# A change to a kernel

A Trainium2 kernel in raw Bass. Each change is traced through the code before it is run; then its result is given, and at the end why.

## The inputs

From the reference program:

~~~python
kernel_name = 'mk_adaln_ffn_d2_seqx_r4_dd6d52'
~~~

The reference program's inputs, by name, type and shape:

~~~text
x: float32 [128, 64, 1024]
cond_128: float32 [128, 128]
fside_S_0: float32 [64]
L0_cond_W0: float32 [128, 128]
L0_cond_b0: float32 [128]
L0_cond_W1: float32 [128, 128]
L0_cond_b1: float32 [128]
L0_cond_W2: float32 [128, 8]
L0_cond_b2: float32 [8]
L0_cond_weight: float32 [8, 64, 64, 1]
L0_cond_bias_k: float32 [8, 64]
L0_ffn_A: float32 [1024, 128]
L0_ffn_B: float32 [1024, 128]
L0_ffn_bias: float32 [1024]
L1_cond_weight: float32 [64, 16, 9]
L1_cond_c_weight: float32 [64, 128]
L1_ffn_W_up: float32 [1024, 1024]
L1_ffn_gate_w: float32 [4, 1024]
L1_ffn_expert_bias: float32 [4]
L1_ffn_lora_A: float32 [4, 8, 1024]
L1_ffn_lora_B: float32 [4, 1024, 8]
~~~

## The kernel

This version passes the check below. Parts that the changes do not touch are left out, as marked.

~~~python
import concourse.bass as bass
from concourse import mybir
from contextlib import ExitStack
NB = 128
C = 64
L = 1024
RK = 128
E = 4
R = 8
NG = 4
NS = 32
NT = 64
WC = 36 + L
CH = [(0, 292), (548, 512), (292, 256)]
OFF = [36, 0, 0]
# ... lines 16 to 21 stand in the diff
    ALU = mybir.AluOpType
    ACT = mybir.ActivationFunctionType
    AX = mybir.AxisListType
    agbD = nc.dram_tensor("agb_scratch", (NB, C), fp32, kind="Internal").ap()
    aggD = nc.dram_tensor("agg_scratch", (NB, C, C), fp32, kind="Internal").ap()
    ctx = ExitStack()
    with ctx:
        place = {"": (nc.sbuf_base + 31) // 32 * 32}
        def sb(name, shape, dt=fp32):
            size = 4
            for n in shape[1:]:
                size *= n
            place[name] = place[""]
            place[""] += (size + 31) // 32 * 32
            assert place[""] <= nc.sbuf_usable_end, (name, place[""], nc.sbuf_usable_end)
            return nc.alloc_sbuf_tensor_at(name, shape, dt, offset=place[name])
        def over(name, base, shape, start=0, dt=fp32):
            return nc.alloc_sbuf_tensor_at(name, shape, dt, offset=place[base] + 4 * start)
        Wh = sb("Wh", [128, 8, WC], f32r)
        Wl = sb("Wl", [128, 8, WC], f32r)
        Wr = over("Wr", "Wl", [128, 8, WC])
        Ah = sb("Ah", [128, 8, 128], f32r)
        Al = sb("Al", [128, 8, 128], f32r)
        Ar = over("Ar", "Al", [128, 8, 128])
        Bh = sb("Bh", [128, 8, RK], f32r)
        Bl = sb("Bl", [128, 8, RK], f32r)
        Br = over("Br", "Bl", [128, 8, RK])
# ... lines 49 to 66 stand in the diff
        u = sb("u", [128, 256])
        agb = sb("agb", [128, 256])
        v = over("v", "u", [128, 256])
# ... lines 70 to 74 left out
        Xd = over("Xd", "Xl", [128, 2, 3, 8, 64])
        Xh = sb("Xh", [128, 2, 3, 8, 64], f32r)
        yh = sb("yh", [128, YR, 8, 128], f32r)
        yl = sb("yl", [128, YR, 8, 128], f32r)
        yr = over("yr", "yl", [128, YR, 8, 128])
        osb = sb("osb", [128, 8, 128])
        zl = sb("zl", [128, E + E * R])
        lg = sb("lg", [128, E])
        mx = sb("mx", [128, 1])
# ... lines 84 to 91 stand in the diff
        pack = small[:, 0:402]
        condT = pack[:, 0:128]
        W0s = pack[:, 128:256]
# ... lines 95 to 106 left out
        ccs = small[:, 704:768]
        agbs = small[:, 768:832]
        ats = over("ats", "Xh", [128, 24], 1024)
        atsT = over("atsT", "Xh", [24, 128], 1056, f32r)
        wkr = over("wkr", "yh", [24, C * C + C])
# ... lines 112 to 118 stand in the diff
        def sem(name):
            return ctx.enter_context(nc.semaphore(name))
# ... lines 121 to 143 stand in the diff
            o = x1[:, (2 * s + i // 2) % XR]
            return o[:, 0:4, 1:129] if i % 2 == 0 else o[:, 4:8, 0:128]
        block = ctx.enter_context(nc.Block())
        @block.sync
        def _(sp):
            def load_xT(s):
                if s >= NS:
                    return
                if s > 0:
                    sp.wait_ge(p_u, s)
                sp.dma_start(xTr[:, :, :], xT[s]).then_inc(d_z, 16)
            def load_x(t):
                if t >= NT:
                    return
                if t >= XR:
                    sp.wait_ge(v_f, 3 * (t - XR) + 3)
# ... lines 160 to 181 left out
            def rx(s, q):
                if s >= NS:
                    return
                sp.wait_ge(v_x1, 4 * s + 2 * q + 2)
                if s > 0:
                    sp.wait_ge(v_xs, 2 * s + q)
                for g in range(2):
                    for b in range(4):
                        p0 = 64 * g + 16 * b
                        sp.dma_start(raw(s, q)[:, 4 * g + b, :], x1[p0:p0 + 16, (2 * s + q) % XR, :, :]).then_inc(d_rx[q], 16)
            def store(t):
                sp.wait_ge(v_f, 3 * t + 3)
                sp.dma_start(out[t], osb[:, :, :]).then_inc(d_st, 16)
            sp.dma_start(pack, mlp).then_inc(d_mlp, 16)
            sp.dma_start(wkr[:, :], wkx).then_inc(d_wk, 16)
            load_xT(0)
            sp.dma_start(Br[:, :, :], Bd).then_inc(d_b, 16)
            sp.dma_start(ccs, ccT).then_inc(d_cc, 16)
            sp.dma_start(fsB[:, :], fsX).then_inc(d_fs, 16)
            sp.dma_start(ebb[:, :], ebias.rearrange("(a n) -> a n", a=1).broadcast_to([128, E])).then_inc(d_eb, 16)
            sp.dma_start(Ar[:, :, :], Ad).then_inc(d_a, 16)
            sp.dma_start(Tr[:, :, 0:2, :], Td).then_inc(d_t, 16)
# ... lines 204 to 211 stand in the diff
            load_agb(1)
            rx(0, 0)
            rx(0, 1)
            load_xT(2)
            sp.wait_ge(d_gw, 16)
            sp.wait_ge(d_gg, 128)
# ... lines 218 to 223 left out
            rx(1, 0)
            rx(1, 1)
            for it in range(NS):
# ... lines 227 to 238 stand in the diff
            pool.memset(ident[:, :], 0.0).then_inc(g_con, 1)
            pool.memset(low[:, :], 1.0).then_inc(g_con, 1)
            pool.wait_ge(g_con, 1)
            pool.affine_select(out=ident[:, :], in_=ident[:, :], compare_op=ALU.not_equal,
                               fill=1.0, base=0, pattern=[[-1, 128]], channel_multiplier=1).then_inc(g_con, 1)
# ... lines 244 to 251 stand in the diff
            pool.tensor_copy(wkh[:, wkc(1)], wkr[:, wkc(1)]).then_inc(g_wk, 1)
# ... lines 253 to 263 stand in the diff
                return act.activation(dst, src, ACT.Copy)
            def txh(s):
                if s >= NS:
                    return
                act.wait_ge(d_z, 16 * (s + 1))
                copy(xTh[:, :, :], xTr[:, :, :]).then_inc(a_txh, 1)
            def ut(s):
                if s >= NS:
# ... lines 272 to 275 left out
                copy(u[:, :], F[4][:, 0:256]).then_inc(a_u, 1)
# ... lines 277 to 281 left out
            def vhi(s):
                if s >= NS:
                    return
                act.wait_ge(v_v, s + 1)
                copy(vh[:, :, :, :, :].rearrange("p q g b n -> p b (q g) n"),
                     v[:, :].rearrange("p (b g n) -> p b g n", b=4, g=4)).then_inc(a_vh, 1)
            def bias(s):
                if s >= NS:
                    return
                for i in range(4):
                    if s == 0 and i == 0:
                        act.wait_ge(d_bi, 16)
                    if s == 0:
                        if i == 0:
                            act.wait_ge(v_ag, 2)
                        else:
                            act.wait_ge(a_ag, i + 2)
                    if s == 1:
                        act.wait_ge(v_ty, i + 1)
                    if s == 2:
                        act.wait_ge(v_x1, 4 + i + 1)
                    if s > 2:
                        act.wait_ge(v_ty, 4 * (s - 2) + i + 1)
                    copy(F[i][:, :], biasb[:, 512 * (i % 2):512 * (i % 2) + 512]).then_inc(a_bi, 1)
            def xs(s, q):
                if s >= NS:
                    return
                act.wait_ge(v_d, 2 * s + q + 1)
                copy(Xh[:, q, 2], raw(s, q)[:, :, 1:128:2])
                copy(Xh[:, q, 0:2], Xd[:, q, 0:2]).then_inc(a_xs, 1)
            def pc(s, g):
                if s >= NS:
                    return
                act.wait_ge(p_p, 4 * s + g + 1)
                if s == 0:
                    act.wait_ge(v_x1, g + 1)
                elif s + 1 < NS:
# ... lines 319 to 326 stand in the diff
                t = 2 * s + q
                act.wait_ge(v_ty, 4 * s + 2 * q + 2)
# ... lines 329 to 341 stand in the diff
            act.activation(h2, F[4][:, 128:256], ACT.Gelu, bias=b1s).then_inc(a_mlp, 1)
            act.wait_ge(v_mlp, 2)
            act.activation(atn, att, ACT.Exp, bias=nmx, accum_out=ssum).then_inc(a_mlp, 1)
            act.wait_ge(d_wk, 16)
            copy(wkh[:, wkc(2)], wkr[:, wkc(2)]).then_inc(a_wk, 1)
            copy(wkh[:, wkc(3)], wkr[:, wkc(3)]).then_inc(a_wk, 1)
            act.wait_ge(d_b, 16)
            copy(Bh[:, :, :], Br[:, :, :]).then_inc(a_b, 1)
# ... lines 350 to 352 left out
            act.wait_ge(v_ag, 2)
            act.wait_ge(a_ag, 6)
            act.wait_ge(g_con, 6)
            for b in range(4):
                h, t = b % 2, b // 2
                act.dma_start(agg[64 * h:64 * h + 64, t, 64 * h:64 * h + 64],
                              stage[b:b + 1, :].rearrange("p (i o) -> p i o", i=C)).then_inc(d_gg, 16)
# ... lines 360 to 421 stand in the diff
                if s >= NS:
                    return
                dve.wait_ge(a_txh, s + 1)
                part = slice(4 * h, 4 * h + 4)
                dve.tensor_tensor(xTl[:, part, :], xTr[:, part, :], xTh[:, part, :].bitcast(fp32), ALU.subtract).then_inc(v_txl, 1)
            def vv(s):
                if s >= NS:
# ... lines 429 to 432 left out
                if s == 0:
                    dve.wait_ge(v_cs, 1)
# ... lines 435 to 446 left out
            def addx(s, i):
                if s >= NS:
                    return
                if i % 2 == 0:
                    t = 2 * s + i // 2
                    dve.wait_ge(d_x[t % XR], 16 * (t // XR + 1))
                dve.wait_ge(p_o, 4 * s + i + 1)
                dst = x1_half(s, i)
                dve.tensor_tensor(dst, F[i][:, :].rearrange("p (c a) -> p c a", c=4), dst, ALU.add).then_inc(v_x1, 1)
            def xd(s, q):
                if s >= NS:
                    return
                dve.wait_ge(d_rx[q], 128 * (s + 1))
                if s > 0:
                    dve.wait_ge(p_c, 4 * (s - 1) + 2 * q + 2)
                x_ = raw(s, q)
                dve.tensor_tensor(Xd[:, q, 0], x_[:, :, 0:128:2], x_[:, :, 1:128:2], ALU.subtract)
                dve.tensor_tensor(Xd[:, q, 1], x_[:, :, 2:129:2], x_[:, :, 1:128:2], ALU.subtract).then_inc(v_d, 1)
            def xs(s, q):
                if s >= NS:
                    return
                dve.wait_ge(a_xs, 2 * s + q + 1)
                dve.tensor_tensor(Xl[:, q, 2], raw(s, q)[:, :, 1:128:2], Xh[:, q, 2].bitcast(fp32), ALU.subtract)
                dve.tensor_tensor(Xl[:, q, 0:2], Xd[:, q, 0:2], Xh[:, q, 0:2].bitcast(fp32), ALU.subtract).then_inc(v_xs, 1)
            def ty(s, g):
                if s >= NS:
                    return
                t = 2 * s + g // 2
                if g % 2 == 0 and t >= YR:
                    dve.wait_ge(p_cc, 3 * (t - YR) + 3)
                dve.wait_ge(p_c, 4 * s + g + 1)
                dve.transpose(yr[:, t % YR].rearrange("p (k r) (g b n) -> p g b k r n", r=2, g=2, b=4)[:, g % 2],
                              F[g][:, :].rearrange("p (b i) -> p b i", i=32)).then_inc(v_ty, 1)
            def ys(s, q):
                if s >= NS:
                    return
                t = 2 * s + q
                dve.wait_ge(a_yh, t + 1)
                dve.tensor_tensor(yl[:, t % YR], yr[:, t % YR], yh[:, t % YR].bitcast(fp32), ALU.subtract).then_inc(v_yl, 1)
# ... lines 486 to 496 stand in the diff
                dve.reduce_max(mx[:, :], lg[:, :], AX.X).then_inc(v_z, 1)
                dve.wait_ge(v_z, 8 * t + 3)
                dve.scalar_tensor_tensor(out=sc[:, :], in0=lg[:, :], scalar=mx[:, 0:1], in1=wts[:, :],
                                         op0=ALU.is_equal, op1=ALU.mult).then_inc(v_z, 1)
                dve.wait_ge(v_z, 8 * t + 4)
                dve.reduce_max(m2[:, :], sc[:, :], AX.X).then_inc(v_z, 1)
                dve.wait_ge(v_z, 8 * t + 5)
                dve.scalar_tensor_tensor(out=zm[:, :].rearrange("p (e r) -> p e r", e=E),
                                         in0=sc[:, :].unsqueeze(2).broadcast_to([128, E, R]), scalar=m2[:, 0:1],
# ... lines 506 to 511 stand in the diff
            def f(t, c):
                lo, hi = SL[c]
                xs_ = x1[:, t % XR, lo:hi, 1:129] if c != 1 else x1[:, t % XR, lo:hi, 0:128]
                if c == 0 and t > 0:
                    dve.wait_ge(d_st, 16 * t)
                dve.wait_ge(p_dl, 3 * t + c + 1)
                dve.tensor_tensor(osb[:, lo:hi, :], O[c][:, OFF[c]:CH[c][1]].rearrange("p (c a) -> p c a", c=hi - lo), xs_,
                                  ALU.add).then_inc(v_f, 1)
# ... lines 520 to 528 stand in the diff
            dve.tensor_reduce(nmx, att, AX.X, ALU.max, negate=True).then_inc(v_mlp, 1)
            dve.wait_ge(a_mlp, 3)
            dve.reciprocal(rs, ssum).then_inc(v_mlp, 1)
            dve.wait_ge(v_mlp, 3)
            dve.tensor_scalar(att, atn, rs, None, ALU.mult).then_inc(v_mlp, 1)
            dve.wait_ge(v_mlp, 4)
            dve.tensor_copy(ats[:, 16:24].bitcast(f32r), att).then_inc(v_mlp, 1)
            dve.wait_ge(v_mlp, 5)
            dve.tensor_tensor(ats[:, 8:16].bitcast(f32r), ats[:, 16:24], att, ALU.subtract).then_inc(v_mlp, 1)
            dve.tensor_scalar(ats[:, 0:8].bitcast(f32r), ats[:, 16:24], -1.0, None, ALU.mult).then_inc(v_mlp, 1)
            dve.wait_ge(g_con, 5)
            for j in range(4):
                if j < 2:
                    dve.wait_ge(g_wk, j + 1)
                else:
                    dve.wait_ge(a_wk, j - 1)
                dve.scalar_tensor_tensor(out=wks[:, wkc(j)], in0=wkr[:, wkc(j)], scalar=low[0:24, 0:1], in1=wkh[:, wkc(j)].bitcast(fp32),
                                         op0=ALU.mult, op1=ALU.subtract).then_inc(v_wk, 1)
                if j == 0:
                    dve.wait_ge(p_mlp, 4)
                    dve.tensor_copy(atsT[:, :], O[0][0:24, 0:128]).then_inc(v_mlp, 1)
            evac(1)
            dve.wait_ge(a_b, 1)
            dve.tensor_tensor(Bl[:, :, :], Br[:, :, :], Bh[:, :, :].bitcast(fp32), ALU.subtract).then_inc(v_b, 1)
            evac(3)
            txl(0, 0)
            txl(0, 1)
            dve.wait_ge(p_agb, 2)
            dve.tensor_copy(agbs, O[1][:, 0:64]).then_inc(v_agb, 1)
# ... lines 558 to 651 stand in the diff
                if s >= NS:
                    return
                pe.wait_ge(v_txl, 2 * s + 2)
                if s == 0:
                    pe.wait_ge(v_b, 1)
                    pe.wait_ge(v_agb, 2)
                else:
                    pe.wait_ge(v_v, s)
                if s > 1:
                    pe.wait_ge(a_pc, 4 * (s - 1))
                for c in range(8):
                    pe.matmul(F[4][:, 0:256], Bh[:, c, :], xTh[:, c, :], start=c == 0, stop=False)
                    pe.matmul(F[4][:, 0:256], Bh[:, c, :], xTl[:, c, :], start=False, stop=False)
                    last = pe.matmul(F[4][:, 0:256], Bl[:, c, :], xTh[:, c, :], start=False, stop=c == 7)
                last.then_inc(p_u, 1)
# ... lines 667 to 679 left out
            def unit_o(s, i):
                if s >= NS:
                    return
                q, h = i // 2, i % 2
                if i == 0:
                    pe.wait_ge(v_vl, s + 1)
                if s == 0 and i == 0:
                    pe.wait_ge(v_a, 1)
                pe.wait_ge(a_bi, 4 * s + i + 1)
                for n_, (w, m) in enumerate(((vh, Ah), (vh, Al), (vl, Ah))):
                    last = pe.matmul(F[i][:, :], w[:, q].rearrange("p g b n -> p (g b n)"),
                                     m[:, 4 * h:4 * h + 4, :].rearrange("p c a -> p (c a)"), start=False, stop=n_ == 2,
                                     skip_group_check=True)
                last.then_inc(p_o, 1)
            def unit_p(s, g):
                if s >= NS:
                    return
                if g % 2 == 0:
# ... lines 698 to 704 stand in the diff
                elif g > 1:
                    pe.wait_ge(a_pc, g - 1)
                b0 = 4 * (g % 2)
                for n_, (w, m) in enumerate(((Th, Xh), (Tl, Xh), (Th, Xl))):
                    last = pe.matmul(pbank(s, g)[:, 0:256], w[:, g, 2, :], m[:, g // 2, 2, b0:b0 + 4, :].rearrange("p b i -> p (b i)"),
                                     start=n_ == 0, stop=n_ == 2)
                last.then_inc(p_p, 1)
            def unit_c(s, g):
                if s >= NS:
                    return
                pe.wait_ge(a_pc, 4 * s + g + 1)
                b0 = 4 * (g % 2)
                dst = F[g][:, :].rearrange("p (b e i) -> p e b i", b=4, e=2)
                for e in range(2):
                    for n_, (w, m) in enumerate(((Th, Xh), (Tl, Xh), (Th, Xl))):
                        last = pe.matmul(dst[:, e], w[:, g, e, :], m[:, g // 2, e, b0:b0 + 4, :],
                                         start=False, stop=n_ == 2, skip_group_check=True)
                last.then_inc(p_c, 1)
            def step_c(t, c, k):
# ... lines 724 to 731 stand in the diff
                    pe.wait_ge(a_zt, t + 1)
                for n_, (w, m) in enumerate(((yh, Wh), (yh, Wl), (yl, Wh))):
                    last = pe.matmul(O[c][:, 0:w_], w[:, t % YR, k, :], m[:, k, c0:c0 + w_],
                                     start=k == 0 and n_ == 0, stop=k == 7 and n_ == 2)
                if k == 7:
                    last.then_inc(p_cc, 1)
            def unit_zt(t):
                pe.wait_ge(v_z, 8 * t + 8)
# ... lines 740 to 753 stand in the diff
                pe.wait_ge(v_wk, c // 2 + 1)
                if c == 0:
                    pe.wait_ge(v_mlp, 8)
# ... lines 757 to 770 stand in the diff
            pe.matmul(F[4][:, 128:256], W1s, h1, start=True, stop=True).then_inc(p_mlp, 1)
            pe.wait_ge(a_mlp, 2)
            pe.matmul(F[4][:, 384:392], h2, W2s, start=True, stop=True).then_inc(p_mlp, 1)
            pe.wait_ge(g_con, 3)
            pe.wait_ge(v_mlp, 7)
            pe.transpose(O[0][0:24, 0:128], ats[:, :], ident[:, :]).then_inc(p_mlp, 1)
            for c in range(8):
                agg_(c)
            pe.wait_ge(v_ag, 1)
            pe.matmul(O[1][:, 0:64], atsT[:, :], wks[:, 4096:4160], start=True, stop=True).then_inc(p_agb, 1)
            for b in range(4):
                last = pe.matmul(F[4][:, 256 + 64 * b:320 + 64 * b], atsT[:, b:b + 1].broadcast_to([24, 128]), wks[:, 4096:4160],
                                 start=True, stop=True)
            last.then_inc(p_agb, 1)
            pe.wait_ge(a_ag, 2)
            pe.wait_ge(v_b, 1)
# ... lines 787 to 830 stand in the diff
                    if n % 24 == 14:
                        unit_dl(t, 0)
                    if n % 24 == 15:
# ... lines 834 to 845 stand in the diff
def laid_out(np, x, cond, fside, W0, b0, W1, b1, W2, b2, wk, bias_k, A, B, fbias, cw, ccw, Wup, gate, ebias, loA, loB):
    pos = np.array([[8 * a + (r + 4) % 8 for a in range(128)] for r in range(8)])
    row = np.array([[8 * (2 * (32 * (k // 2 % 2) + p % 32) + k // 4) + 2 * (p // 32) + k % 2 for k in range(8)] for p in range(128)])
    xT = x.reshape(NS, 256, 8, 128).transpose(0, 3, 2, 1)
    xt = x.reshape(NS, 4, 2, 2, 16, L).transpose(0, 2, 3, 1, 4, 5).reshape(NT, 128, L)[:, :, pos]
    xP = np.zeros((NT, 128, 8, 129), np.float32)
    xP[:, :, 0:4, 1:129] = xt[:, :, 0:4]
    xP[:, :, 4:8, 0:128] = xt[:, :, 4:8]
    biasP = fbias[pos.reshape(-1)]
    condT = cond.T
    mlp = np.concatenate([condT, W0, W1, W2, np.broadcast_to(b2[None, :], (128, 8)), b0[:, None], b1[:, None]], axis=1)
    wkx = np.concatenate([wk.reshape(8, C, C).transpose(0, 2, 1).reshape(8, C * C), bias_k], axis=1)
# ... lines 858 to 864 stand in the diff
            for blk in range(2):
                k = 8 * blk + r - o
                if 0 <= k <= 8:
                    Td[:, r, :, blk, o, :] = cw[:, :, k].reshape(NG, 16, 16).transpose(2, 0, 1)
    Td = Td.reshape(128, NG, 2, 128)
    cols = np.concatenate([gate, loA.reshape(E * R, L), Wup[pos.reshape(-1)]], axis=0)
    Wd = cols.T[row]
    Ld = loB[:, pos.reshape(-1), :].transpose(0, 2, 1).reshape(E * R, L)
# ... lines 873 to 891 left out
~~~

## The check

Each version is built for the chip and then run in the instruction-level simulator with its race detector on. The run must end, and the outputs must be finite and agree with the reference within bounds. A version can fail by a data race, a semaphore race, a deadlock, NaN or inf, wrong values, a read of memory that it has not written, or a refusal by the build. The simulator fills memory that was never written with NaN and refuses most reads of bytes that still belong to an earlier tile. The race detector takes semaphore waits and drains, with what follows from them, as order. Queue order serves between TensorE's matmuls and transposes, except in the row-tile case below; on another engine it does not order a compute instruction's write after an earlier compute instruction's read, whatever the distance. It also counts as data races, when nothing orders them, two engines on one PSUM bank and 32-partition quadrant, reads included; two matmuls from different row tiles of one tiling mode into one bank and quadrant; and two Pool instructions in which different Q7 cores both read or both write the same 16 partitions, the cores being counted from each operand's start partition. A wait on an engine's compute instruction covers its earlier compute instructions. Most reads of SBUF or PSUM bytes last written under another tensor's name are refused, padding included.

## Change 1, to the kernel above

~~~diff
--- before.py
+++ after.py
@@ -16,6 +16,7 @@
 SL = [(0, 2), (4, 8), (2, 4)]
 XR = 6
 YR = 3
+WP = [(0, 0, 4), (0, 4, 8), (1, 0, 4), (1, 4, 8), (2, 0, 4), (2, 4, 8)]
 def adaln_ffn(nc, xT, xP, mlp, wkx, Bd, Ad, biasP, ccT, fsX, Td, Wd, Ld, ebias, out):
     fp32 = mybir.dt.float32
     f32r = mybir.dt.float32r
@@ -49,18 +50,16 @@
         Th = sb("Th", [128, NG, 3, 128], f32r)
         Tl = sb("Tl", [128, NG, 3, 128], f32r)
         Tr = over("Tr", "Tl", [128, NG, 3, 128])
-        Ls = sb("Ls", [99, L], f32r)
+        Ls = sb("Ls", [96, L], f32r)
         biasb = sb("biasb", [128, L])
         ident = sb("ident", [128, 128])
         agg = sb("agg", [128, 2, 128])
-        cbn = sb("cbn", [128, NS, 2])
-        cb3 = sb("cb3", [128, NT, 3])
-        gsB = sb("gsB", [128, 36])
+        cbX = sb("cbX", [128, NG, NB])
         csB = sb("csB", [128, 1])
-        fsB = sb("fsB", [128, 2])
+        fsB = sb("fsB", [128, NG])
         ebb = sb("ebb", [128, E])
         wts = sb("wts", [128, E])
-        low = sb("low", [128, 2])
+        low = sb("low", [128, 1])
         xTh = sb("xTh", [128, 8, 256], f32r)
         xTl = sb("xTl", [128, 8, 256], f32r)
         xTr = over("xTr", "xTl", [128, 8, 256])
@@ -84,8 +83,8 @@
         sc = sb("sc", [128, E])
         m2 = sb("m2", [128, 1])
         zm = sb("zm", [128, E * R])
-        zs = sb("zs", [128, 99])
-        zst = sb("zst", [99, 128], f32r)
+        zs = sb("zs", [128, 96])
+        zst = sb("zst", [96, 128], f32r)
         O = [ctx.enter_context(nc.psum_tensor(f"O{i}", [128, 512], fp32)) for i in range(3)]
         F = [ctx.enter_context(nc.psum_tensor(f"F{i}", [128, 512], fp32)) for i in range(5)]
         small = over("small", "Xh", [128, 1024])
@@ -112,7 +111,7 @@
         wks = over("wks", "yh", [24, C * C + C], 0, f32r)
         wkh = over("wkh", "Wh", [24, C * C + C], 4 * WC, f32r)
         stage = over("stage", "x1", [128, C * C], 2 * 8 * 129)
-        ccX = over("ccX", "yl", [128, 2, 4, 2, 4, 16], 1088)
+        ccX = over("ccX", "yl", [128, NG, 8, 16], 1088)
         onesr = over("onesr", "yl", [128, 128], 2112, f32r)
         Lr = over("Lr", "Xh", [96, L], 1536)
         Xr2 = over("Xr2", "yl", [128, 8, 129], 2240)
@@ -121,23 +120,23 @@
         g_con, g_wk, g_cc = (sem(n) for n in ("g_con", "g_wk", "g_cc"))
         d_mlp, d_wk, d_b, d_a, d_bi, d_cc, d_fs, d_t, d_l, d_eb = (
             sem(n) for n in ("d_mlp", "d_wk", "d_b", "d_a", "d_bi", "d_cc", "d_fs", "d_t", "d_l", "d_eb"))
-        d_w = [sem(f"d_w{k}") for k in range(8)]
+        d_w = [sem(f"d_w{k}") for k in range(6)]
         d_z, d_abw, d_gw, d_ag, d_gg, d_st = (
             sem(n) for n in ("d_z", "d_abw", "d_gw", "d_ag", "d_gg", "d_st"))
         d_x = [sem(f"d_x{j}") for j in range(XR)]
         d_rx = [sem(f"d_rx{q}") for q in range(2)]
-        p_mlp, p_ag, p_agb, p_cb, p_ws = (sem(n) for n in ("p_mlp", "p_ag", "p_agb", "p_cb", "p_ws"))
+        p_mlp, p_ag, p_agb, p_cs, p_cb = (sem(n) for n in ("p_mlp", "p_ag", "p_agb", "p_cs", "p_cb"))
         p_u, p_tu, p_v, p_o, p_p, p_c, p_cc, p_zt, p_dl = (sem(n) for n in ("p_u", "p_tu", "p_v", "p_o", "p_p", "p_c", "p_cc", "p_zt", "p_dl"))
-        a_mlp, a_wk, a_b, a_ag, a_a, a_t, a_l, a_w, a_ws = (sem(n) for n in ("a_mlp", "a_wk", "a_b", "a_ag", "a_a", "a_t", "a_l", "a_w", "a_ws"))
+        a_mlp, a_wk, a_b, a_ag, a_a, a_t, a_l, a_w = (sem(n) for n in ("a_mlp", "a_wk", "a_b", "a_ag", "a_a", "a_t", "a_l", "a_w"))
         a_txh, a_u, a_tu, a_vh, a_xs, a_bi, a_pc, a_yh, a_zt = (sem(n) for n in ("a_txh", "a_u", "a_tu", "a_vh", "a_xs", "a_bi", "a_pc", "a_yh", "a_zt"))
-        v_mlp, v_wk, v_ag, v_agb, v_b, v_cs, v_a, v_t, v_cb, v_l, v_w, v_ws = (
-            sem(n) for n in ("v_mlp", "v_wk", "v_ag", "v_agb", "v_b", "v_cs", "v_a", "v_t", "v_cb", "v_l", "v_w", "v_ws"))
+        v_mlp, v_wk, v_ag, v_agb, v_b, v_cs, v_a, v_t, v_cb, v_l, v_w = (
+            sem(n) for n in ("v_mlp", "v_wk", "v_ag", "v_agb", "v_b", "v_cs", "v_a", "v_t", "v_cb", "v_l", "v_w"))
         v_txl, v_v, v_vl, v_x1, v_d, v_xs, v_ty, v_yl, v_z, v_f = (sem(n) for n in ("v_txl", "v_v", "v_vl", "v_x1", "v_d", "v_xs", "v_ty", "v_yl", "v_z", "v_f"))
         AGB = (O[0], O[1], O[2], F[0], F[1], F[2], F[3], O[0])
         def wkc(j):
             return slice(1024 * j, 1024 * j + (1024 if j < 3 else 1088))
         def pbank(s, g):
-            return O[1] if s == 0 and g % 2 == 1 else F[4]
+            return O[1 + g % 2] if s == 0 else F[4]
         def raw(s, q):
             return Xr2 if s == 0 and q == 1 else Xr
         def x1_half(s, i):
@@ -204,8 +203,9 @@
             sp.dma_start(biasb[:, :], biasP.rearrange("(o n) -> o n", o=1).broadcast_to([128, L])).then_inc(d_bi, 16)
             load_x(0)
             load_x(1)
-            for k in range(8):
-                sp.dma_start(Wr[:, k, :], Wd[:, k, :]).then_inc(d_w[k], 16)
+            for j, (c, k0, k1) in enumerate(WP):
+                c0, w_ = CH[c]
+                sp.dma_start(Wr[:, k0:k1, c0:c0 + w_], Wd[:, k0:k1, c0:c0 + w_]).then_inc(d_w[j], 16)
             sp.dma_start(Lr[:, :], Ld).then_inc(d_l, 16)
             load_xT(1)
             load_agg(1)
@@ -227,12 +227,15 @@
                 load_xT(it + 3)
                 load_agg(it + 3)
                 load_agb(it + 3)
-                rx(it + 2, 0)
+                if it > 0:
+                    rx(it + 2, 0)
                 store(2 * it)
                 load_x(2 * it + 6)
-                rx(it + 2, 1)
+                rx(it + 2, 1 if it > 0 else 0)
                 store(2 * it + 1)
                 load_x(2 * it + 7)
+                if it == 0:
+                    rx(2, 1)
             sp.wait_ge(d_st, 16 * NT)
         @block.gpsimd
         def _(pool):
@@ -244,8 +247,6 @@
             pool.wait_ge(g_con, 2)
             pool.affine_select(out=low[:, 0:1], in_=low[:, 0:1], compare_op=ALU.is_ge, fill=0.0, base=-16,
                                pattern=[[0, 1]], channel_multiplier=1).then_inc(g_con, 1)
-            pool.affine_select(out=low[:, 1:2], in_=low[:, 1:2], compare_op=ALU.is_ge, fill=0.0, base=-98,
-                               pattern=[[0, 1]], channel_multiplier=1).then_inc(g_con, 1)
             pool.memset(agg[:, :, :], 0.0).then_inc(g_con, 1)
             pool.wait_ge(d_wk, 16)
             pool.tensor_copy(wkh[:, wkc(0)], wkr[:, wkc(0)]).then_inc(g_wk, 1)
@@ -253,11 +254,8 @@
             pool.memset(onesr[:, :].bitcast(fp32), 1.0).then_inc(g_con, 1)
             for i in range(E):
                 pool.memset(wts[:, i:i + 1], float(E - i)).then_inc(g_con, 1)
-            pool.memset(ccX[:, :, :, :, :, :], 0.0).then_inc(g_cc, 1)
             pool.wait_ge(d_cc, 16)
-            pool.wait_ge(g_cc, 1)
-            for b in range(4):
-                pool.tensor_copy(ccX[:, :, b, :, b, :], ccs.rearrange("p (q g n) -> p q g n", q=2, g=2)).then_inc(g_cc, 1)
+            pool.tensor_copy(ccX[:, :, :, :], ccs.rearrange("p (g c) -> p g c", g=NG).unsqueeze(2).broadcast_to([128, NG, 8, 16])).then_inc(g_cc, 1)
         @block.scalar
         def _(act):
             def copy(dst, src):
@@ -319,8 +317,13 @@
                     act.wait_ge(v_x1, 4 * (s + 1) + g + 1)
                 else:
                     act.wait_ge(v_ty, 4 * (s - 1) + g + 1)
-                copy(F[g][:, :].rearrange("p (b e i) -> p b e i", b=4, e=2),
-                     pbank(s, g)[:, 0:256].rearrange("p (b i) -> p b i", b=4).unsqueeze(2).broadcast_to([128, 4, 2, 64])).then_inc(a_pc, 1)
+                if s == 0 and g == 0:
+                    act.wait_ge(v_cb, 4)
+                for b in range(4):
+                    last = act.activation(F[g][:, 128 * b:128 * b + 128].rearrange("p (e i) -> p e i", e=2),
+                                          pbank(s, g)[:, 64 * b:64 * b + 64].unsqueeze(1).broadcast_to([128, 2, 64]),
+                                          ACT.Identity, bias=cbX[:, g, 4 * s + b:4 * s + b + 1])
+                last.then_inc(a_pc, 1)
             def ys(s, q):
                 if s >= NS:
                     return
@@ -329,13 +332,15 @@
                 copy(yh[:, t % YR], yr[:, t % YR]).then_inc(a_yh, 1)
             def zt(t):
                 act.wait_ge(p_zt, t + 1)
-                copy(zst[:, :], O[2][0:99, 0:128]).then_inc(a_zt, 1)
+                copy(zst[:, :], O[2][0:96, 0:128]).then_inc(a_zt, 1)
             def evac(c):
                 act.wait_ge(p_ag, c + 1)
                 copy(stage[:, 512 * c:512 * c + 512], AGB[c][:, :]).then_inc(a_ag, 1)
-            def w(k):
-                act.wait_ge(d_w[k], 16)
-                copy(Wh[:, k, :], Wr[:, k, :]).then_inc(a_w, 1)
+            def w(j):
+                c, k0, k1 = WP[j]
+                c0, w_ = CH[c]
+                act.wait_ge(d_w[j], 16)
+                copy(Wh[:, k0:k1, c0:c0 + w_], Wr[:, k0:k1, c0:c0 + w_]).then_inc(a_w, 1)
             act.wait_ge(p_mlp, 1)
             act.activation(h1, F[4][:, 0:128], ACT.Gelu, bias=b0s).then_inc(a_mlp, 1)
             act.wait_ge(p_mlp, 2)
@@ -360,62 +365,74 @@
             act.wait_ge(d_a, 16)
             copy(Ah[:, :, :], Ar[:, :, :]).then_inc(a_a, 1)
             bias(0)
+            w(0)
             ut(0)
             act.wait_ge(v_agb, 1)
             act.dma_start(agbD, agbs).then_inc(d_abw, 16)
             tuu(0)
-            w(0)
+            act.wait_ge(v_wk, 4)
+            w(1)
             vhi(0)
             act.dma_start(aggD.rearrange("n i o -> n (i o)"), stage[:, :]).then_inc(d_gw, 16)
             act.wait_ge(v_t, 1)
             copy(Th[:, :, :, :], Tr[:, :, :, :]).then_inc(a_t, 1)
-            for k in range(1, 4):
-                w(k)
-            act.wait_ge(v_wk, 4)
-            w(4)
-            w(5)
             txh(1)
-            w(6)
-            w(7)
-            act.wait_ge(d_l, 16)
-            copy(Ls[0:96, :], Lr[:, :]).then_inc(a_l, 1)
-            act.wait_ge(p_cb, 2)
+            w(2)
+            w(3)
+            act.wait_ge(p_cb, 1)
             act.wait_ge(d_abw, 16)
             xs(0, 0)
             ut(1)
             tuu(1)
             vhi(1)
-            act.wait_ge(v_l, 1)
-            xs(0, 1)
-            for c in range(3):
-                act.wait_ge(p_ws, c + 1)
-                copy(Ls[96:99, 128 * SL[c][0]:128 * SL[c][1]], O[c][96:99, OFF[c]:CH[c][1]]).then_inc(a_ws, 1)
             pc(0, 0)
             pc(0, 1)
+            xs(0, 1)
+            ys(0, 0)
             pc(0, 2)
-            ys(0, 0)
             pc(0, 3)
             txh(2)
+            bias(1)
+            act.wait_ge(d_l, 16)
+            copy(Ls[:, :], Lr[:, :]).then_inc(a_l, 1)
+            w(4)
+            w(5)
             ys(0, 1)
-            bias(1)
-            xs(1, 0)
             bias(2)
             for it in range(NS):
                 ut(it + 2)
                 tuu(it + 2)
-                vhi(it + 2)
-                xs(it + 1, 1)
-                zt(2 * it)
+                if it == 0:
+                    zt(0)
+                    vhi(2)
+                    xs(1, 0)
+                else:
+                    vhi(it + 2)
+                    if it > 1:
+                        xs(it + 1, 1)
+                    zt(2 * it)
+                    if it == 1:
+                        xs(2, 1)
                 txh(it + 3)
                 pc(it + 1, 0)
                 pc(it + 1, 1)
-                pc(it + 1, 2)
-                ys(it + 1, 0)
-                pc(it + 1, 3)
-                xs(it + 2, 0)
-                ys(it + 1, 1)
-                zt(2 * it + 1)
-                bias(it + 3)
+                if it == 0:
+                    ys(1, 0)
+                    xs(1, 1)
+                    zt(1)
+                    pc(1, 2)
+                    pc(1, 3)
+                    ys(1, 1)
+                    bias(3)
+                    xs(2, 0)
+                else:
+                    pc(it + 1, 2)
+                    ys(it + 1, 0)
+                    pc(it + 1, 3)
+                    xs(it + 2, 0)
+                    ys(it + 1, 1)
+                    zt(2 * it + 1)
+                    bias(it + 3)
         @block.vector
         def _(dve):
             def txl(s, h):
@@ -486,11 +503,7 @@
             def zc(t):
                 zz = zs[:, 0:96].rearrange("p (t n) -> p t n", t=3)
                 dve.wait_ge(p_cc, 3 * t + 1)
-                dve.scalar_tensor_tensor(out=zl[:, :], in0=gsB[:, :], scalar=cbn[:, t // 2, t % 2:t % 2 + 1], in1=O[0][:, 0:36],
-                                         op0=ALU.mult, op1=ALU.add).then_inc(v_z, 1)
-                if t > 0:
-                    dve.wait_ge(p_zt, t)
-                dve.tensor_copy(zs[:, 96:99].bitcast(f32r), cb3[:, t, :])
+                dve.tensor_copy(zl[:, :], O[0][:, 0:36]).then_inc(v_z, 1)
                 dve.wait_ge(v_z, 8 * t + 1)
                 dve.tensor_tensor(lg[:, :], zl[:, 0:4], ebb[:, :], ALU.add).then_inc(v_z, 1)
                 dve.wait_ge(v_z, 8 * t + 2)
@@ -506,6 +519,8 @@
                                          in1=zl[:, E:E + E * R].rearrange("p (e r) -> p e r", e=E),
                                          op0=ALU.is_equal, op1=ALU.mult).then_inc(v_z, 1)
                 dve.wait_ge(v_z, 8 * t + 6)
+                if t > 0:
+                    dve.wait_ge(p_zt, t)
                 dve.tensor_copy(zz[:, 0::2, :].bitcast(f32r), zm[:, :].unsqueeze(1).broadcast_to([128, 2, 32])).then_inc(v_z, 1)
                 dve.wait_ge(v_z, 8 * t + 7)
                 dve.tensor_tensor(zz[:, 1, :].bitcast(f32r), zm[:, :], zz[:, 0, :], ALU.subtract).then_inc(v_z, 1)
@@ -520,9 +535,12 @@
             def evac(c):
                 dve.wait_ge(p_ag, c + 1)
                 dve.tensor_copy(stage[:, 512 * c:512 * c + 512], AGB[c][:, :]).then_inc(v_ag, 1)
-            def w(k):
-                dve.wait_ge(a_w, k + 1)
-                dve.tensor_tensor(Wl[:, k, :], Wr[:, k, :], Wh[:, k, :].bitcast(fp32), ALU.subtract).then_inc(v_w, 1)
+            def w(j):
+                c, k0, k1 = WP[j]
+                c0, w_ = CH[c]
+                dve.wait_ge(a_w, j + 1)
+                dve.tensor_tensor(Wl[:, k0:k1, c0:c0 + w_], Wr[:, k0:k1, c0:c0 + w_],
+                                  Wh[:, k0:k1, c0:c0 + w_].bitcast(fp32), ALU.subtract).then_inc(v_w, 1)
             dve.wait_ge(p_mlp, 3)
             dve.tensor_tensor(att, F[4][:, 384:392], b2s, ALU.add).then_inc(v_mlp, 1)
             dve.wait_ge(v_mlp, 1)
@@ -558,94 +576,112 @@
             dve.tensor_copy(agb[:, :], F[4][:, 256:512]).then_inc(v_agb, 1)
             dve.wait_ge(d_t, 16)
             dve.tensor_tensor(Tr[:, :, 2, :], Tr[:, :, 0, :], Tr[:, :, 1, :], ALU.add).then_inc(v_t, 1)
-            dve.wait_ge(d_fs, 16)
-            dve.wait_ge(p_cb, 2)
+            dve.wait_ge(p_cs, 1)
             dve.tensor_copy(csB[:, :], O[2][:, 64:65]).then_inc(v_cs, 1)
-            for q in range(2):
-                dve.tensor_scalar(cbn[:, :, q], O[2][:, 32 * q:32 * q + 32], fsB[:, q:q + 1], None, ALU.add).then_inc(v_cb, 1)
             dve.wait_ge(a_a, 1)
             dve.tensor_tensor(Al[:, :, :], Ar[:, :, :], Ah[:, :, :].bitcast(fp32), ALU.subtract).then_inc(v_a, 1)
-            cbf = cbn[:, :, :].rearrange("p s q -> p (s q)")
-            dve.wait_ge(v_cb, 2)
-            dve.tensor_copy(cb3[:, :, 2].bitcast(f32r), cbf).then_inc(v_cb, 1)
             w(0)
             vv(0)
-            dve.wait_ge(v_cb, 3)
-            dve.tensor_tensor(cb3[:, :, 1].bitcast(f32r), cb3[:, :, 2], cbf, ALU.subtract).then_inc(v_cb, 1)
-            dve.tensor_scalar(cb3[:, :, 0].bitcast(f32r), cb3[:, :, 2], -1.0, None, ALU.mult).then_inc(v_cb, 1)
             vlo(0)
+            w(1)
+            addx(0, 0)
+            addx(0, 1)
+            dve.wait_ge(d_fs, 16)
+            dve.wait_ge(p_cb, 1)
+            for g in range(NG):
+                dve.tensor_scalar(cbX[:, g, :], O[0][:, 128 * g:128 * g + 128], fsB[:, g:g + 1], None, ALU.add).then_inc(v_cb, 1)
+            addx(0, 2)
+            addx(0, 3)
             dve.wait_ge(a_t, 1)
             dve.tensor_tensor(Tl[:, :, :, :], Tr[:, :, :, :], Th[:, :, :, :].bitcast(fp32), ALU.subtract).then_inc(v_t, 1)
-            addx(0, 0)
-            addx(0, 1)
-            w(1)
-            addx(0, 2)
-            addx(0, 3)
-            w(2)
-            w(3)
-            w(4)
-            w(5)
             txl(1, 0)
             txl(1, 1)
-            w(6)
-            w(7)
+            w(2)
             xd(0, 0)
-            dve.wait_ge(a_l, 1)
-            dve.tensor_tensor(Ls[64:96, :], Lr[64:96, :], Ls[64:96, :].bitcast(fp32), ALU.subtract).then_inc(v_l, 1)
             xs(0, 0)
             vv(1)
             vlo(1)
             xd(0, 1)
-            xs(0, 1)
-            dve.wait_ge(a_ws, 1)
-            dve.tensor_copy(gsB[:, :], O[0][:, 0:36]).then_inc(v_ws, 1)
-            for c in range(3):
-                lo, hi = 128 * SL[c][0], 128 * SL[c][1]
-                dve.wait_ge(a_ws, c + 1)
-                dve.scalar_tensor_tensor(out=Ls[96:99, lo:hi], in0=O[c][96:99, OFF[c]:CH[c][1]], scalar=low[96:99, 1:2],
-                                         in1=Ls[96:99, lo:hi].bitcast(fp32), op0=ALU.mult, op1=ALU.subtract).then_inc(v_ws, 1)
             ty(0, 0)
             ty(0, 1)
             ys(0, 0)
+            xs(0, 1)
+            w(3)
             ty(0, 2)
             ty(0, 3)
+            for i in range(4):
+                addx(1, i)
             txl(2, 0)
             txl(2, 1)
-            ys(0, 1)
-            for i in range(4):
-                addx(1, i)
-            xd(1, 0)
-            xs(1, 0)
             dve.wait_ge(d_eb, 16)
-            dve.wait_ge(v_cb, 5)
             for it in range(NS):
                 t = 2 * it
-                xd(it + 1, 1)
+                if it > 1:
+                    xd(it + 1, 1)
                 zc(t)
+                if it == 0:
+                    dve.wait_ge(a_l, 1)
+                    dve.tensor_tensor(Ls[64:96, :], Lr[64:96, :], Ls[64:96, :].bitcast(fp32), ALU.subtract).then_inc(v_l, 1)
+                    w(4)
                 vv(it + 2)
                 vlo(it + 2)
-                xs(it + 1, 1)
-                addx(it + 2, 0)
-                addx(it + 2, 1)
-                f(t, 0)
-                addx(it + 2, 2)
-                addx(it + 2, 3)
-                f(t, 1)
-                txl(it + 3, 0)
-                ty(it + 1, 0)
-                ty(it + 1, 1)
-                txl(it + 3, 1)
-                f(t, 2)
-                xd(it + 2, 0)
-                ys(it + 1, 0)
-                ty(it + 1, 2)
-                ty(it + 1, 3)
-                zc(t + 1)
-                xs(it + 2, 0)
-                ys(it + 1, 1)
-                f(t + 1, 0)
-                f(t + 1, 1)
-                f(t + 1, 2)
+                if it == 0:
+                    w(5)
+                    ys(0, 1)
+                    xd(1, 0)
+                    f(0, 0)
+                    addx(2, 0)
+                    addx(2, 1)
+                    xs(1, 0)
+                    addx(2, 2)
+                    addx(2, 3)
+                    f(0, 1)
+                if it == 1:
+                    xd(2, 1)
+                    xs(2, 1)
+                if it > 1:
+                    xs(it + 1, 1)
+                if it > 0:
+                    addx(it + 2, 0)
+                    addx(it + 2, 1)
+                    f(t, 0)
+                    addx(it + 2, 2)
+                    addx(it + 2, 3)
+                    f(t, 1)
+                if it == 0:
+                    txl(3, 0)
+                    txl(3, 1)
+                    f(0, 2)
+                    ty(1, 0)
+                    ty(1, 1)
+                    ys(1, 0)
+                    xd(1, 1)
+                    zc(1)
+                    xs(1, 1)
+                    f(1, 0)
+                    f(1, 1)
+                    ty(1, 2)
+                    ty(1, 3)
+                    f(1, 2)
+                    ys(1, 1)
+                    xd(2, 0)
+                    xs(2, 0)
+                else:
+                    txl(it + 3, 0)
+                    ty(it + 1, 0)
+                    ty(it + 1, 1)
+                    txl(it + 3, 1)
+                    f(t, 2)
+                    xd(it + 2, 0)
+                    ys(it + 1, 0)
+                    ty(it + 1, 2)
+                    ty(it + 1, 3)
+                    zc(t + 1)
+                    xs(it + 2, 0)
+                    ys(it + 1, 1)
+                    f(t + 1, 0)
+                    f(t + 1, 1)
+                    f(t + 1, 2)
         @block.tensor
         def _(pe):
             def unit_u(s):
@@ -698,7 +734,10 @@
                     pe.wait_ge(v_xs, 2 * s + g // 2 + 1)
                 if s == 0 and g == 0:
                     pe.wait_ge(v_t, 2)
-                if g == 0:
+                if s == 0 and g == 0:
+                    pe.wait_ge(v_agb, 1)
+                    pe.wait_ge(v_cs, 1)
+                if s > 0 and g == 0:
                     pe.wait_ge(v_v, min(s + 2, NS))
                 elif s > 0:
                     pe.wait_ge(a_pc, 4 * s + g)
@@ -724,8 +763,10 @@
                 c0, w_ = CH[c]
                 if c == 0 and k == 0:
                     pe.wait_ge(v_yl, t + 1)
-                if t == 0 and k == 0:
-                    pe.wait_ge(v_ws, c + 2)
+                if t == 0 and k % 4 == 0:
+                    pe.wait_ge(v_w, 2 * c + k // 4 + 1)
+                if t == 0 and c == 0 and k == 0:
+                    pe.wait_ge(v_cb, 4)
                 if t > 0 and k == 0:
                     pe.wait_ge(v_f, 3 * (t - 1) + c + 1)
                 if c == 2 and k == 0:
@@ -740,14 +781,13 @@
                 if t > 0:
                     pe.wait_ge(v_f, 3 * t)
                 else:
-                    pe.wait_ge(v_ws, 4)
-                pe.transpose(O[2][0:99, 0:128], zs[:, :], ident[:, :]).then_inc(p_zt, 1)
+                    pe.wait_ge(v_cs, 1)
+                pe.transpose(O[2][0:96, 0:128], zs[:, :], ident[:, :]).then_inc(p_zt, 1)
             def unit_dl(t, c):
                 if c == 0:
                     pe.wait_ge(a_zt, t + 1)
                 if t == 0 and c == 0:
                     pe.wait_ge(v_l, 1)
-                    pe.wait_ge(v_ws, 4)
                 pe.matmul(O[c][:, OFF[c]:CH[c][1]], zst[:, :], Ls[:, 128 * SL[c][0]:128 * SL[c][1]], start=False, stop=True,
                           skip_group_check=True).then_inc(p_dl, 1)
             def agg_(c):
@@ -757,14 +797,6 @@
                 if c == 7:
                     pe.wait_ge(a_ag, 1)
                 pe.matmul(AGB[c][:, :], atsT[:, :], wks[:, 512 * c:512 * c + 512], start=True, stop=True).then_inc(p_ag, 1)
-            def wsum(c):
-                c0, w_ = CH[c]
-                for k in range(8):
-                    if c == 0:
-                        pe.wait_ge(v_w, k + 1)
-                    pe.matmul(O[c][:, 0:w_], onesr[:, :], Wh[:, k, c0:c0 + w_], start=k == 0, stop=False)
-                    last = pe.matmul(O[c][:, 0:w_], onesr[:, :], Wl[:, k, c0:c0 + w_], start=False, stop=k == 7)
-                last.then_inc(p_ws, 1)
             pe.wait_ge(d_mlp, 16)
             pe.matmul(F[4][:, 0:128], W0s, condT, start=True, stop=True).then_inc(p_mlp, 1)
             pe.wait_ge(a_mlp, 1)
@@ -787,44 +819,40 @@
             pe.wait_ge(g_con, 7)
             for c in range(8):
                 pe.matmul(O[2][:, 64:66], Bh[:, c, :], onesr[:, 0:2], start=c == 0, stop=False)
-                pe.matmul(O[2][:, 64:66], Bl[:, c, :], onesr[:, 0:2], start=False, stop=c == 7)
-            pe.wait_ge(g_cc, 5)
-            for q in range(2):
-                for b in range(4):
-                    last = pe.matmul(O[2][:, 32 * q:32 * q + 32], ccX[:, q, b].rearrange("p g b n -> p (g b n)"),
-                                     condT[:, b:128:4], start=b == 0, stop=b == 3)
-                last.then_inc(p_cb, 1)
+                last = pe.matmul(O[2][:, 64:66], Bl[:, c, :], onesr[:, 0:2], start=False, stop=c == 7)
+            last.then_inc(p_cs, 1)
             unit_u(0)
             unit_tu(0)
             unit_v(0)
+            pe.wait_ge(a_ag, 6)
+            pe.wait_ge(g_cc, 1)
+            for g in range(NG):
+                last = pe.matmul(O[0][:, 128 * g:128 * g + 128], ccX[:, g].rearrange("p o c -> p (o c)"), condT, start=True, stop=True)
+            last.then_inc(p_cb, 1)
             for i in range(4):
                 unit_o(0, i)
             unit_u(1)
             unit_tu(1)
             unit_v(1)
-            wsum(0)
-            wsum(1)
-            wsum(2)
-            pe.wait_ge(v_ws, 3)
             unit_p(0, 0)
             unit_p(0, 1)
             unit_c(0, 0)
-            unit_p(0, 2)
             unit_c(0, 1)
-            unit_p(0, 3)
-            unit_c(0, 2)
-            unit_c(0, 3)
-            for i in range(4):
-                unit_o(1, i)
             for it in range(NS):
                 for n in range(48):
                     t = 2 * it + n // 24
                     step_c(t, n % 24 // 8, n % 8)
-                    if n == 3:
+                    if it == 0 and n in (1, 2):
+                        unit_p(0, n + 1)
+                    if it == 0 and n in (3, 4):
+                        unit_c(0, n - 1)
+                    if it == 0 and n in (5, 6, 7, 8):
+                        unit_o(1, n - 5)
+                    if n == (9 if it == 0 else 3):
                         unit_u(it + 2)
-                    if n == 7:
+                    if n == (12 if it == 0 else 7):
                         unit_tu(it + 2)
-                    if n == 9:
+                    if n == (14 if it == 0 else 9):
                         unit_v(it + 2)
                     if n % 24 == 12:
                         unit_zt(t)
@@ -834,12 +862,14 @@
                         unit_dl(t, 1)
                     if n % 24 == 23:
                         unit_dl(t, 2)
-                    if n in (13, 14, 15, 16):
-                        unit_o(it + 2, n - 13)
-                    if n in (18, 21, 26, 30):
-                        unit_c(it + 1, {18: 0, 21: 1, 26: 2, 30: 3}[n])
-                    if n in (16, 18, 22, 26):
-                        unit_p(it + 1, {16: 0, 18: 1, 22: 2, 26: 3}[n])
+                    no = 18 if it == 0 else 13
+                    if no <= n < no + 4:
+                        unit_o(it + 2, n - no)
+                    pp, cc = ((24, 27, 41, 44), (26, 29, 43, 46)) if it == 0 else ((16, 18, 22, 26), (19, 21, 26, 30))
+                    if n in cc:
+                        unit_c(it + 1, cc.index(n))
+                    if n in pp:
+                        unit_p(it + 1, pp.index(n))
 _INS = ['x', 'cond_128', 'fside_S_0', 'L0_cond_W0', 'L0_cond_b0', 'L0_cond_W1', 'L0_cond_b1', 'L0_cond_W2', 'L0_cond_b2',
         'L0_cond_weight', 'L0_cond_bias_k', 'L0_ffn_A', 'L0_ffn_B', 'L0_ffn_bias', 'L1_cond_weight', 'L1_cond_c_weight',
         'L1_ffn_W_up', 'L1_ffn_gate_w', 'L1_ffn_expert_bias', 'L1_ffn_lora_A', 'L1_ffn_lora_B']
@@ -858,7 +888,7 @@
     wkx = np.concatenate([wkx, wkx, wkx], axis=0)
     Bd = B.reshape(8, 128, RK).transpose(1, 0, 2)
     Ad = A[pos].transpose(2, 0, 1)
-    fsX = np.broadcast_to(fside.reshape(2, 2, 1, 16), (2, 2, 4, 16)).reshape(2, 128).T
+    fsX = np.tile(fside.reshape(NG, 16).T, (8, 1))
     Td = np.zeros((16, 8, NG, 2, 8, 16), np.float32)
     for r in range(8):
         for o in range(8):
~~~

### Trace

1. The hunks in the diff's order:
- Constants: `WP` cuts W into six blocks (column group, k half).
- Allocation: `Ls`, `zs` and `zst` go from 99 to 96 rows or columns; `cbX` [128,4,128] replaces `cbn`, `cb3` and `gsB`; `fsB` becomes [128,4]; `low` becomes one column.
- Overlays: `ccX` becomes [128,4,8,16] on `yl` at 1088. `Lr` stays as a context line.
- Semaphores: `d_w` drops to six; `p_cs` is added; `p_ws`, `a_ws` and `v_ws` are removed. `pbank` becomes `O[1 + g % 2]` for s = 0.
- Sync: W loads by block; rx order changes for it = 0.
- Pool: one broadcast copy fills `ccX`; g_con loses one increment.
- ACT: `pc` adds `cbX` through Identity; `zt` takes 96 rows; `w` works by block; prologue and first trips are reordered.
- DVE: `zc` copies `O[0]`; `cbX` is computed; prologue and trips are reordered.
- PE: `wsum` is removed, four `cb` matmuls are added, and the first trip is interleaved.
- Host: `fsX` is tiled to (128, 4).

2. W blocks. `CH` gives columns 0–291, 548–1059 and 292–547, which together are 0–1059 = WC, each with k 0–4 and 4–8. `wkh` sits in `Wh` at float 4·1060 = 4240 and holds 4160 floats, to 8400. Does w(0) or w(1) spoil it? w(0) writes k 0–3, below 4240. w(1) writes k 4–7 after `act.wait_ge(v_wk, 4)`, when the last DVE use of `wkh` is done. This closes.

3. `ccX` spans 1088–1599 of `yl` and `onesr` starts at 2112, so there is no overlap between them. PE waits `g_cc` 1 before reading `ccX`; Pool waits `d_cc` before filling it. Partition (o, c) of the product is 16·o + c, and `fsX` tiles 16 rows eight times, so the bias matches. This closes.

4. Bank `O[0]` for `cb`: `AGB[7]` is `O[0]`, and `pe.wait_ge(a_ag, 6)` covers its evacuation (ACT takes six of the eight). The four matmuls use columns 0–511, each a complete group, so the shared zero region harms no sum. DVE reads after `p_cb` 1; step_c(0,0,0) waits `v_cb` 4 before writing `O[0]` again. This closes.

5. Bank `O[2]` for s = 0: `csB` is read before `v_cs` 1, and unit_p(0,0) waits `v_cs` 1 and `v_agb` 1, which cover `O[2]` and `O[1]`. unit_p(0,3) reuses `O[2]` after `a_pc` 2. unit_c(0,3) waits `a_pc` 4 at n = 4, before step_c(0,1,0) at n = 8 and unit_zt at n = 12. The bank changes hands in order.

6. First trip progress: step_c(0,0,0) needs `v_yl` 1, `v_w` 1 and `v_cb` 4. DVE reaches ys(0,0) after ty(0,0) and ty(0,1), which need `p_c` 2, issued before the loop. ACT reaches ys(0,0) after pc(0,1) and xs(0,1), the latter needing `v_d` 2, which DVE gives earlier. At n = 16 PE needs `v_w` 5; DVE's w(4) follows zc(0), which needs `p_cc` 1 from n = 7. No cycle appears.

7. `small` is on `Xh` floats 0–1023 and `ats` ends below 1536. xs(0,0) writes `Xh[:, 0]`, floats 0–1535, after `p_cb` 1 and `d_abw` 16. `condT`, `ccs` and `agbs` are finished by then. This closes.

8. `Lr = over("Lr", "Xh", [96, L], 1536)` occupies floats 1536–2559 of `Xh`. `Xh` is [128,2,3,8,64], so `Xh[:, 1]` is floats 1536–3071. Does anything keep xs(0,1) away until `Lr` has been used? The removed ACT lines were `act.wait_ge(d_l, 16)` with `copy(Ls[0:96, :], Lr[:, :])`, and `act.wait_ge(v_l, 1)` immediately before `xs(0, 1)`. Both used to stand ahead of that write.

9. The new ACT order is xs(0,0), ut(1), tuu(1), vhi(1), pc(0,0), pc(0,1), xs(0,1), ys(0,0), pc(0,2), pc(0,3), txh(2), bias(1), and only then `act.wait_ge(d_l, 16)` and `copy(Ls[:, :], Lr[:, :])`. So `copy(Xh[:, q, 2], ...)` with q = 1 writes floats 2560–3071, beyond `Lr`; `copy(Xh[:, q, 0:2], ...)` writes 1536–2559, exactly `Lr`.

10. Can another wait order the DMA into `Lr` ahead of that write? ACT has waited `d_w[0]` to `d_w[3]`, `d_z`, and through `v_d` 2 the `d_rx[1]` transfers. None is `d_l`. The rx transfers are issued later on SP. Thus the `Lr` DMA write and ACT's `Xh` write touch the same bytes in partitions 0–95, with no wait on `d_l` between them.

11. Later consequences: ACT's `Lr` read takes bytes last written under `Xh`, which the check refuses if reached; DVE's `Lr[64:96, :]` read does the same. Each schedule is wrong.

12. Forecast: the overlay fault is certain. Its first event is likely the unordered write of xs(0,1) against the `Lr` DMA, ahead in ACT order of the refused read. A data race is the likeliest first report, with the stale read as the alternative.

Verdict before the run: it fails with a data race (chance of passing: 4 in 100).

### Result

The version read memory that it had not written, or went out of bounds.

~~~text
RuntimeError: Attempt to read data for sbuf tensor Lr_105 (id: 62) accessed memory that's potentially conflicting with
  - Xh_83 (line 38, 
~~~

## Trying a fix

Steps 8 to 11 found it: tensor `Lr_105` (id 62) is read after `xs(0, 1)` wrote `Xh_83` (line 38) over floats 1536–2559. Both `Lr` reads, ACT's and DVE's, must again precede that write, with `v_l` 1 ordering it; relocation would need unproved space.

~~~diff
--- before.py
+++ after.py
@@ -380,4 +380,6 @@
             w(2)
             w(3)
+            act.wait_ge(d_l, 16)
+            copy(Ls[:, :], Lr[:, :]).then_inc(a_l, 1)
             act.wait_ge(p_cb, 1)
             act.wait_ge(d_abw, 16)
@@ -388,4 +390,5 @@
             pc(0, 0)
             pc(0, 1)
+            act.wait_ge(v_l, 1)
             xs(0, 1)
             ys(0, 0)
@@ -394,6 +397,4 @@
             txh(2)
             bias(1)
-            act.wait_ge(d_l, 16)
-            copy(Ls[:, :], Lr[:, :]).then_inc(a_l, 1)
             w(4)
             w(5)
@@ -599,4 +600,6 @@
             w(2)
             xd(0, 0)
+            dve.wait_ge(a_l, 1)
+            dve.tensor_tensor(Ls[64:96, :], Lr[64:96, :], Ls[64:96, :].bitcast(fp32), ALU.subtract).then_inc(v_l, 1)
             xs(0, 0)
             vv(1)
@@ -621,6 +624,4 @@
                 zc(t)
                 if it == 0:
-                    dve.wait_ge(a_l, 1)
-                    dve.tensor_tensor(Ls[64:96, :], Lr[64:96, :], Ls[64:96, :].bitcast(fp32), ALU.subtract).then_inc(v_l, 1)
                     w(4)
                 vv(it + 2)
~~~

`d_l` orders the load before ACT's copy, `a_l` orders that before DVE's subtraction, and `v_l` orders both reads before `xs(0, 1)`. The load is issued before both rx groups and DVE's new wait needs only ACT work already reachable, so no cycle appears. Space and counts stay equal. The remaining risk is a second fault in the reordered first trips, such as another overlay or a left-out wait, which the early stop hid. Chance of passing: 83 in 100.

The patched version passed the check.

The pass confirms that loading and using `Lr` before `xs(0, 1)` cures the fault, and that no second fault stood behind it in the check; the patched version was not run on a chip. It gives up one part of the change, the late `Ls` copy and subtraction, and keeps the rest. The code shows another place: `osb` is first written by `f(0, 0)`, but `Xr2` spills into its first 200 floats and would have to move first. No hunk was tested alone.

## Why change 1 failed

The deciding rule comes from the check's text: most reads of bytes last written under another tensor's name are refused. Before the change, ACT's copy of `Lr` came first in program order, and `act.wait_ge(v_l, 1)` held `xs(0, 1)` behind DVE's read. A chip would be harmed (not run): `bias(1)` stands before ACT's copy of `Lr` and waits `v_ty` 4, which rests on `v_xs` 2 and so on `a_xs` 2. The write of `xs(0, 1)` is therefore complete before the copy reads, and with the load landed before that write `Ls` receives activations.

The trace in hindsight. Steps 8, 9 and 11 reached the cause; step 12 ranked the reports wrongly. It put "the unordered write of xs(0,1) against the `Lr` DMA" first, assuming that the detector would report that pair before the refused read. Nothing printed shows this order of reports. The code has no wait on `d_l` ahead of `xs(0, 1)`, but that is not what the run reported. The conflict with `Xh` fits a load that landed before ACT's `xs(0, 1)`, and in that order step 9's overwrite makes the refusal certain.

Step 11's claim about `unit_p` is false, since that reads `m[:, g // 2, 2, ...]`, floats 1024–1535 for g below 2 and 2560–3071 otherwise, outside `Lr`.

Step 3 compared only `ccX` with `onesr` and never measured `Xr2`: 2240 + 1032 = 3272, 200 floats past the 3072 of `yl` and into `osb`. The kernel before the change and the patched version have the same spill and pass, so it is not this fault.

To carry over. When a reordering moves a write ahead of the last read of an overlay on the same bytes, work out the shared range in floats. Forecast the refused read where the write comes after the overlay's load and before that read. Where nothing orders the write and the load, a data race is a possible report too.
